# A change to a kernel

A Trainium2 kernel in Tile for eight cores. Each change is traced through the code before it is run; then its result is given, and at the end why.

## The inputs

From the reference program:

~~~python
kernel_name = 'mk_seq_postln_d1_jaxref_r4_0ec9a3'
~~~

The reference program's inputs, by name, type and shape, before any split over the cores:

~~~text
L0_attn_hidden_states: bfloat16 [4, 1024, 512]
L0_attn_Wq: bfloat16 [512, 512]
L0_attn_Wk: bfloat16 [512, 512]
L0_attn_Wv: bfloat16 [512, 512]
L0_attn_Wo: bfloat16 [512, 512]
L0_attn_learnable_bias: bfloat16 [32, 256]
L0_attn_softmax_offset: bfloat16 [32]
L0_ffn_weight: bfloat16 [512, 512]
L0_ffn_bias: bfloat16 [512]
~~~

## The kernel

This version passes the check below. Lines that stand in the diff are not repeated here, as marked.

~~~python
import numpy as np
import ml_dtypes
import concourse.bass as bass
import concourse.tile as tile
from concourse import mybir
F32 = mybir.dt.float32
BF = mybir.dt.bfloat16
U32 = mybir.dt.uint32
ACT = mybir.ActivationFunctionType
ALU = mybir.AluOpType
AX = mybir.AxisListType
# ... lines 12 to 23 stand in the diff
    half = HD // 2
    inv = 1.0 / 10000.0 ** (np.arange(half, dtype=np.float32) / half)
    fr = np.outer(np.arange(S, dtype=np.float32), inv.astype(np.float32))
    c, s = np.cos(fr), np.sin(fr)
    p = np.arange(128) % HD
    cos = c[:, p % half].T
    sin = (np.where(p < half, -1.0, 1.0)[None, :] * s[:, p % half]).T
    cs = np.stack([cos, sin], axis=1)
# ... lines 32 to 41 stand in the diff
    wq, wk, wv, wo = (ins["L0_attn_W" + c] for c in "qkvo")
# ... lines 43 to 67 stand in the diff
        lbt = ctile([H, 256], BF, "lbt")
# ... lines 69 to 118 stand in the diff
        nc.sync.dma_start(out=wfr[:], in_=wf[:, :])
        fbias = ctile([128, 512], BF, "fbias")
# ... lines 121 to 139 stand in the diff
                out=am[:], in_=src.rearrange("p (g k) -> p g k", k=32), axis=AX.X,
                op=ALU.max, apply_absolute_value=True,
            )
            nc.vector.tensor_scalar_max(am[:], am[:], 1.1754943508222875e-38)
            sc = pool.tile([P, 16], F32, name="q_sc")
            nc.vector.tensor_scalar(
                out=sc[:].bitcast(U32), in0=am[:].bitcast(U32), scalar1=0x7F800000,
                scalar2=None, op0=ALU.bitwise_and,
            )
            s4 = pool.tile([P, 16], F32, name="q_s4")
            hi = pool.tile([P, 16], F32, name="q_hi")
            lo = pool.tile([P, 16], F32, name="q_lo")
            nc.vector.tensor_scalar_mul(s4[:], sc[:], 0.25)
            nc.vector.tensor_scalar_mul(hi[:], sc[:], 1.5)
            nc.vector.tensor_scalar_mul(lo[:], sc[:], -1.5)
            e = pool.tile([P, 512], F32, name="q_e")
            nc.vector.tensor_scalar(
                out=e[:].bitcast(U32), in0=src.bitcast(U32), scalar1=0x7F800000,
                scalar2=None, op0=ALU.bitwise_and,
            )
            g = lambda ap: ap.rearrange("p (g k) -> p g k", k=32)
            b = lambda ap: ap.unsqueeze(2).to_broadcast([P, 16, 32])
            nc.vector.tensor_tensor(out=g(e[:]), in0=g(e[:]), in1=b(s4[:]), op=ALU.max)
            r = pool.tile([P, 512], F32, name="q_r")
            C = 1.5 * 2.0**22
            nc.vector.scalar_tensor_tensor(out=r[:], in0=e[:], scalar=C, in1=src, op0=ALU.mult, op1=ALU.add)
            nc.vector.scalar_tensor_tensor(out=r[:], in0=e[:], scalar=-C, in1=r[:], op0=ALU.mult, op1=ALU.add)
            nc.vector.tensor_tensor(out=g(r[:]), in0=g(r[:]), in1=b(hi[:]), op=ALU.min)
            nc.vector.tensor_tensor(out=g(outt), in0=g(r[:]), in1=b(lo[:]), op=ALU.max)
        wfT = ctile([128, 8, 4, 64], BF, "wfT")
        def ffn_weight():
            wff = wk2.tile([64, 512], F32, name="x1")
            nc.gpsimd.tensor_copy(wff[:], wfr[:])
            wfq = wk2.tile([64, 512], BF, name="aq")
            quant(wff[:], wfq[:], wk2, 64)
            yield
            wfT_m = ctile([128, 4, 64], BF, "wfT_m")
            pt = ps_m.tile([128, 4, 64], BF, name="misc")
            for k in range(4):
                nc.tensor.transpose(pt[:, k, :], wfq[:, 128 * k : 128 * k + 128], ident[0:64, 0:64])
            nc.vector.tensor_copy(wfT_m[:], pt[:])
            with tc.collective(replica_groups=GROUPS, shared_outs=[wfT[:]], sems=1) as cc:
                (recv,) = cc.sems
                inc = cc.remote_dma_broadcast_einops(
                    wfT[:].rearrange("p s k n -> p s (k n)"),
# ... lines 185 to 381 stand in the diff
            mv = wk2.tile([128, 2], F32, name="bmv")
            nc.vector.bn_aggr(mv[:], st[:])
            ve = wk2.tile([128, 1], F32, name="ve")
            nc.gpsimd.tensor_scalar_add(ve[:], mv[:, 1:2], 1e-5)
            rs = wk2.tile([128, 1], F32, name="rs")
            nc.gpsimd.tensor_tensor(out=rs[:], in0=ve[:], in1=mhalf[:], op=ALU.pow)
# ... lines 388 to 394 stand in the diff
            y = wk2.tile([128, 512], F32, name="y")
            nc.vector.tensor_tensor(out=y[:], in0=ps[:], in1=xq[:, t, :], op=ALU.add)
            x1 = wk2.tile([128, 512], F32, name="x1")
            layernorm(y, x1[:])
            yield
            z = wk2.tile([128, 512], F32, name="z")
            nc.gpsimd.tensor_tensor(out=z[:], in0=x1[:], in1=fbias[:], op=ALU.add)
            a = wk2.tile([128, 512], BF, name="aq")
            quant(x1[:], a[:], wk2, 128)
            yield
            pt = ps_m.tile([128, 4, 128], BF, name="misc")
            for k in range(4):
                nc.tensor.transpose(pt[:, k, :], a[:, 128 * k : 128 * k + 128], ident)
            aT = wk2.tile([128, 4, 128], BF, name="aT")
            nc.vector.tensor_copy(aT[:], pt[:])
            ps = ps_m.tile([128, 512], F32, name="misc")
            for k in range(4):
                nc.tensor.matmul(ps[:], lhsT=aT[:, k, :], rhs=wfT[:, :, k, :], start=(k == 0), stop=(k == 3))
            y2 = wk2.tile([128, 512], F32, name="y2")
            nc.vector.tensor_tensor(out=y2[:], in0=ps[:], in1=z[:], op=ALU.add)
            yield
            mine = wk2.tile([128, 512], BF, name="mine")
            layernorm(y2, mine[:])
            every = wk2.tile([128, 8, 512], BF, name="every")
            with tc.collective(replica_groups=GROUPS, shared_outs=[every[:]], sems=1) as cc:
# ... lines 420 to 450 stand in the diff
~~~

## The check

Each version is built for the chip and then run in the instruction-level simulator with its race detector on. The run must end, and the outputs must be finite and agree with the reference within bounds. A version can fail by a data race, a semaphore race, a deadlock, NaN or inf, wrong values, a read of memory that it has not written, or a refusal by the build. The simulator fills memory that was never written with NaN and refuses most reads of bytes that still belong to an earlier tile. Tile gives a tile its slot at its first write; tiles of one tag take their slots in the order in which the code first writes them, while other ready work may be reordered; a deadlock over slots is found when the kernel is built.

## Change 1, to the kernel above

~~~diff
--- before.py
+++ after.py
@@ -12,12 +12,18 @@
 GROUPS = [list(range(8))]
 S = 1024
 D = 512
-H = 32
+H = 16
 HD = 16
 NT = 4
+S_BUFS, O_BUFS, M_BUFS = 3, 1, 1
 def input_shard_spec():
     return {
         "L0_attn_hidden_states": (("core_a", "core_b"), None, None),
+        "L0_attn_Wq": ("hbm", None),
+        "L0_attn_Wk": ("hbm", None),
+        "L0_attn_Wv": ("hbm", None),
+        "L0_attn_learnable_bias": ("hbm", None),
+        "L0_attn_softmax_offset": ("hbm",),
         "L0_ffn_weight": (("core_a", "core_b", "hbm"), None),
     }
 def _tables():
@@ -32,10 +38,12 @@
     ident = np.eye(128)
     swap = np.zeros((128, 128))
     swap[np.arange(128), np.arange(128) ^ 8] = 1.0
-    mats = np.stack([ident, swap], axis=1)
-    bf = ml_dtypes.bfloat16
-    csr = cs.reshape(128, 2, 8, 128)[:, :, :, ::-1].reshape(128, 2, S)
-    return np.ascontiguousarray(csr).astype(bf), np.ascontiguousarray(mats).astype(bf)
+    mats = np.stack([ident, swap, ident[::-1]], axis=1)
+    mask = np.zeros((128, 8, 128))
+    for h in range(8):
+        mask[16 * h : 16 * h + 16, h, :] = 1.0
+    f = lambda a: np.ascontiguousarray(a).astype(ml_dtypes.bfloat16)
+    return f(cs), f(mats), f(mask)
 def kernel(tc: tile.TileContext, ins: dict, outs: list) -> None:
     nc = tc.nc
     x = ins["L0_attn_hidden_states"]
@@ -43,25 +51,23 @@
     lb, off = ins["L0_attn_learnable_bias"], ins["L0_attn_softmax_offset"]
     wf, fb = ins["L0_ffn_weight"], ins["L0_ffn_bias"]
     out = outs[0]
-    csr_np, mats_np = _tables()
-    csr_d = nc.inline_tensor(csr_np, name="roper")
-    qm_np = np.zeros((128, 2), np.float32)
-    pp = np.arange(128) % 32
-    qm_np[:, 0] = np.where(pp < 16, 0.25, 0.0)
-    qm_np[:, 1] = np.where(pp >= 16, 0.25, 0.0)
-    qm_d = nc.inline_tensor(qm_np, name="qm_tab")
+    cs_np, mats_np, mask_np = _tables()
+    cs_d = nc.inline_tensor(cs_np, name="rope_tab")
     mats_d = nc.inline_tensor(mats_np, name="mats_tab")
+    mask_d = nc.inline_tensor(mask_np, name="mask_tab")
     pid = nc.partition_id()
     par = pid % 2
+    bat = pid // 2
     from contextlib import ExitStack
     with ExitStack() as ctx:
         cst = ctx.enter_context(tc.sbuf_pool(name="cst", bufs=1))
         wk2 = ctx.enter_context(tc.sbuf_pool(name="wk2", bufs=2))
-        wk3 = ctx.enter_context(tc.sbuf_pool(name="wk3", bufs=3))
-        ps_s = ctx.enter_context(tc.psum_pool(name="ps_s", bufs=2))
-        ps_o = ctx.enter_context(tc.psum_pool(name="ps_o", bufs=2))
-        ps_m = ctx.enter_context(tc.psum_pool(name="ps_m", bufs=2))
-        dram = nc.dram_tensor("epad_d", [H, 704], BF)
+        ppool = ctx.enter_context(tc.sbuf_pool(name="ppool", bufs=8))
+        ps_s = ctx.enter_context(tc.psum_pool(name="ps_s", bufs=S_BUFS))
+        ps_o = ctx.enter_context(tc.psum_pool(name="ps_o", bufs=O_BUFS))
+        ps_m = ctx.enter_context(tc.psum_pool(name="ps_m", bufs=M_BUFS))
+        ROWL = 512
+        epad = nc.dram_tensor("epad_d", [H, ROWL], BF)
         def ctile(shape, dt, name):
             return cst.tile(shape, dt, name=name)
         xr = x[0]
@@ -69,50 +75,45 @@
         nc.scalar.dma_start(out=lbt[:], in_=lb[:, :])
         offb = ctile([128, H], BF, "offb")
         nc.scalar.dma_start(out=offb[:], in_=off[:].unsqueeze(0).to_broadcast([128, H]))
-        qmask = ctile([128, 2], F32, "qmask")
-        nc.scalar.dma_start(out=qmask[:], in_=qm_d[:, :])
-        wkT = ctile([128, 4, 512], BF, "wkT")
-        wqT = ctile([128, 4, 512], BF, "wqT")
-        wvT = ctile([128, 4, 512], BF, "wvT")
+        wkT = ctile([128, 4, 256], BF, "wkT")
+        wqT = ctile([128, 4, 256], BF, "wqT")
+        wvT = ctile([128, 4, 256], BF, "wvT")
         woT = ctile([128, 4, 512], BF, "woT")
         xT = [ctile([128, 4, 256], BF, f"xT{t}") for t in range(NT)]
         cs = ctile([128, 2, S], BF, "cs")
-        mats = ctile([128, 2, 128], BF, "mats")
-        ident, swap = mats[:, 0, :], mats[:, 1, :]
+        mats = ctile([128, 3, 128], BF, "mats")
+        mask = ctile([128, 8, 128], BF, "mask")
+        ident, swap, flip = mats[:, 0, :], mats[:, 1, :], mats[:, 2, :]
         nc.sync.dma_start_transpose(out=xT[0][:], in_=xr[0:256, :])
         nc.sync.dma_start_transpose(out=wkT[:], in_=wk[:, :])
         nc.scalar.dma_start(out=mats[:], in_=mats_d[:, :, :])
-        nc.scalar.dma_start(out=cs[:], in_=csr_d[:, :, :])
+        nc.scalar.dma_start(out=cs[:, :, 0:256], in_=cs_d[:, :, 0:256])
         nc.sync.dma_start_transpose(out=wqT[:], in_=wq[:, :])
+        nc.scalar.dma_start(out=mask[:], in_=mask_d[:, :, :])
         nc.sync.dma_start_transpose(out=wvT[:], in_=wv[:, :])
         warm = ctile([128, 512], BF, "warm")
         nc.gpsimd.memset(warm[:], 0.0)
         wps = ps_s.tile([128, 2, 512], F32, name="S")
         for i in range(9):
             nc.tensor.matmul(wps[:, i % 2, :], lhsT=warm[:, 0:128], rhs=warm[:], start=True, stop=True)
-        ROWL = 640
         ev = ctile([H, ROWL], BF, "ev")
-        nc.vector.memset(ev[:, 0:191], 0.0)
-        nc.vector.memset(ev[:, 447:ROWL], 1.0)
-        nc.scalar.activation(ev[:, 191:447], lbt[:], ACT.Exp)
+        nc.vector.memset(ev[:, 0:128], 1.0)
+        nc.vector.memset(ev[:, 384:ROWL], 0.0)
+        nc.scalar.activation(ev[:, 128:384], lbt[:, ::-1], ACT.Exp)
         expoff = ctile([128, H], F32, "expoff")
         nc.scalar.activation(expoff[:], offb[:], ACT.Exp)
-        epad = dram
-        nc.sync.dma_start(out=epad[:, bass.ds((1 - par) * 64, ROWL)], in_=ev[:])
+        nc.scalar.dma_start(out=epad[:, :], in_=ev[:])
         eb = ctile([128, H, 384], BF, "eb")
         for h0 in range(0, H, 8):
             base = epad[:, :]
-            ebr = wk2.tile([128, 8, 320], BF, name="ebr")
-            nc.gpsimd.dma_start(
-                out=ebr[:],
-                in_=bass.AP(tensor=base.tensor, offset=base.offset + h0 * 704 + 128,
-                            ap=[[1, 128], [704, 8], [1, 320]]),
+            nc.scalar.dma_start(
+                out=eb[:, h0 : h0 + 8, :],
+                in_=bass.AP(tensor=base.tensor, offset=base.offset + h0 * ROWL,
+                            ap=[[1, 128], [ROWL, 8], [1, 384]]),
             )
-            ev6 = eb[:, h0 : h0 + 8, :].rearrange("p h (d u r) -> p h d u r", u=2, r=64)
-            for d in range(3):
-                for u in range(2):
-                    nc.gpsimd.tensor_copy(ev6[:, :, d, u, :], ebr[:, :, 128 * d : 128 * d + 64])
-        for t in range(1, NT):
+        nc.sync.dma_start_transpose(out=xT[1][:], in_=xr[256:512, :])
+        nc.sync.dma_start(out=cs[:, :, 256:S], in_=cs_d[:, :, 256:S])
+        for t in range(2, NT):
             nc.sync.dma_start_transpose(out=xT[t][:], in_=xr[256 * t : 256 * t + 256, :])
         nc.sync.dma_start_transpose(out=woT[:], in_=wo[:, :])
         wfr = ctile([64, 512], BF, "wfr")
@@ -121,19 +122,10 @@
         nc.sync.dma_start(out=fbias[:], in_=fb[:].unsqueeze(0).to_broadcast([128, 512]))
         xq = ctile([128, NT, 512], BF, "xq")
         for t in range(NT):
-            for a in range(2):
-                src = xr[128 * (2 * t + a) : 128 * (2 * t + a) + 128, :]
-                nc.sync.dma_start(
-                    out=xq[64 * a : 64 * a + 64, t, :], in_=src[bass.ds(par * 64, 64), :]
-                )
+            src = xr[256 * t : 256 * t + 256, :]
+            nc.sync.dma_start(out=xq[:, t, :], in_=src[bass.ds(par * 128, 128), :])
         mhalf = ctile([128, 1], F32, "mhalf")
         nc.vector.memset(mhalf[:], -0.5)
-        csq = ctile([128, 2, NT, 128], BF, "csq")
-        for i in range(2):
-            nc.vector.tensor_copy(
-                csq[:, i].rearrange("p t (a r) -> p (t a) r", r=64),
-                cs[:, i].rearrange("p (n q) -> p n q", q=128)[:, :, bass.ds((1 - par) * 64, 64)][:, :, ::-1],
-            )
         def quant(src, outt, pool, P):
             am = pool.tile([P, 16], F32, name="q_am")
             nc.vector.tensor_reduce(
@@ -185,197 +177,152 @@
                     wfT_m[:].rearrange("p k n -> p (k n)"), remote_sem=recv, repeat="R p f -> S p R f")
                 cc.wait_inc(recv, inc, acquire=[wfT[:]])
             yield
-        NP = 6
-        pt0 = [ctile([128, 4, 256], BF, f"pz{i}") for i in range(2)]
-        pbd = [ctile([128, 2, 512], BF, f"pb{i}") for i in range(NP)]
-        for tz in pt0 + pbd:
-            nc.gpsimd.memset(tz[:, :, 0:64], 0.0)
-        kT = [ctile([128, 4, 256], BF, f"kT{t}") for t in range(NT)]
-        qT = [[ctile([128, 4, 128], BF, f"qT{t}_{e}") for e in range(2)] for t in range(NT)]
-        V = [ctile([128, H, 17], BF, f"V{j}") for j in range(8)]
-        for j in range(8):
-            nc.gpsimd.memset(V[j][:, :, 16:17], 1.0)
-        def rope(t, ps, cosv, sinv, c, outs_):
-            kb = wk2.tile([128, 512], BF, name="kb")
-            nc.scalar.copy(kb[:], ps)
-            ps2 = ps_m.tile([128, 512], F32, name="misc")
-            nc.tensor.matmul(ps2[:], lhsT=swap, rhs=kb[:], start=True, stop=True)
-            m1 = wk2.tile([128, 512], BF, name="m1")
-            m2 = wk2.tile([128, 512], BF, name="m2")
-            v = lambda t_: t_[:].rearrange("p (c r) -> p c r", c=c)
-            eng = nc.vector if t < 2 else nc.gpsimd
-            eng.tensor_tensor(out=v(m1), in0=v(kb), in1=cosv, op=ALU.mult)
-            nc.vector.tensor_tensor(out=v(m2), in0=v(ps2), in1=sinv, op=ALU.mult)
-            eng.tensor_tensor(out=outs_, in0=v(m1), in1=v(m2), op=ALU.add)
+        kT = [ctile([128, 2, 256], BF, f"kT{t}") for t in range(NT)]
+        qm = [ctile([128, 2, 8, 128], BF, f"qm{n}") for n in range(8)]
+        for n in range(2, 8):
+            nc.gpsimd.memset(qm[n][:], 0.0)
+        V = [ctile([128, 2, H, 17], BF, f"V{t}") for t in range(NT)]
+        for t in range(NT):
+            nc.gpsimd.memset(V[t][:, :, :, 16:17], 1.0)
         def proj(t):
             if t == 0:
                 sa = ps_s.tile([128, 2, 512], F32, name="S")
-                sb = ps_s.tile([128, 2, 512], F32, name="S")
-                pss = iter([sa[:, 0, :], sa[:, 1, :], sb[:, 0, :], sb[:, 1, :]])
+                pss = iter([sa[:, 0, :], sa[:, 1, :]])
             def mps():
                 if t == 0:
                     r = next(pss, None)
                     if r is not None:
                         return r
                 return ps_m.tile([128, 512], F32, name="misc")[:]
-            xTr = wk2.tile([128, 4, 256], BF, name="xTr")
-            ceng = nc.vector if t == 0 else nc.gpsimd
-            for a in range(2):
-                ceng.tensor_copy(
-                    xTr[:, :, 128 * a : 128 * a + 128], xT[t][:, :, 128 * a : 128 * a + 128][:, :, ::-1])
-            xqT = wk2.tile([128, 4, 2, 64], BF, name="xqT")
-            nc.vector.tensor_copy(
-                xqT[:],
-                xT[t][:].rearrange("p k (n q) -> p k n q", q=128)[:, :, :, bass.ds(par * 64, 64)],
-            )
-            yield
-            def kproj(cp):
+            csv = [cs[:, i : i + 1, 256 * t : 256 * t + 256].to_broadcast([128, 2, 256]) for i in range(2)]
+            def project(wT):
                 ps = mps()
-                for c2 in range(2):
-                    c = 2 * cp + c2
+                for c in range(2):
                     for k in range(4):
                         nc.tensor.matmul(
-                            ps[:, 256 * c2 : 256 * c2 + 256],
-                            lhsT=wkT[:, k, 128 * c : 128 * c + 128],
-                            rhs=xTr[:, k, :], start=(k == 0), stop=(k == 3),
-                        )
-                tb = lambda i: cs[:, i : i + 1, 256 * t : 256 * t + 256].to_broadcast([128, 2, 256])
-                rope(t, ps, tb(0), tb(1), 2, kT[t][:, 2 * cp : 2 * cp + 2, :])
-            def qproj():
-                ps = mps()
-                for c in range(4):
-                    for k in range(4):
-                        nc.tensor.matmul(
-                            ps[:, 128 * c : 128 * c + 128],
-                            lhsT=wqT[:, k, 128 * c : 128 * c + 128],
-                            rhs=xqT[:, k, :, :].rearrange("p a r -> p (a r)"), start=(k == 0), stop=(k == 3),
-                        )
-                qr = wk2.tile([128, 4, 128], BF, name="qr")
-                tb = lambda i: csq[:, i, t : t + 1, :].to_broadcast([128, 4, 128])
-                rope(t, ps, tb(0), tb(1), 4, qr[:])
-                for e in range(2):
-                    nc.vector.tensor_scalar_mul(qT[t][e][:], qr[:], qmask[:, e : e + 1])
-            def vproj(j):
-                ps = mps()
+                            ps[:, 256 * c : 256 * c + 256], lhsT=wT[:, k, 128 * c : 128 * c + 128],
+                            rhs=xT[t][:, k, :], start=(k == 0), stop=(k == 3))
+                    if c == 0:
+                        yield None
+                kb = wk2.tile([128, 2, 256], BF, name="kb")
+                nc.scalar.copy(kb[:].rearrange("p c r -> p (c r)"), ps)
+                if t == 0:
+                    nc.tensor.matmul(ps, lhsT=swap, rhs=kb[:].rearrange("p c r -> p (c r)"), start=True, stop=True)
+                    sw = ps.rearrange("p (c r) -> p c r", c=2)
+                else:
+                    sw_t = wk2.tile([128, 2, 256], BF, name="ksw")
+                    for g in range(16):
+                        q = g ^ 1
+                        nc.sync.dma_start(out=sw_t[8 * g : 8 * g + 8], in_=kb[8 * q : 8 * q + 8])
+                    sw = sw_t[:]
+                yield kb, sw
+            def rope(kb, sw, dst):
+                m1 = wk2.tile([128, 2, 256], BF, name="m1")
+                m2 = wk2.tile([128, 2, 256], BF, name="m2")
+                eng = nc.vector if t == 0 else nc.gpsimd
+                eng.tensor_tensor(out=m1[:], in0=kb[:], in1=csv[0], op=ALU.mult)
+                nc.vector.tensor_tensor(out=m2[:], in0=sw, in1=csv[1], op=ALU.mult)
+                nc.vector.tensor_tensor(out=dst, in0=m1[:], in1=m2[:], op=ALU.add)
+            for kv in project(wqT):
+                if kv is None:
+                    yield
+            qk_, qs_ = kv
+            yield
+            for kv in project(wkT):
+                if kv is None:
+                    yield
+            kk_, ks_ = kv
+            yield
+            qr = wk2.tile([128, 2, 2, 128], BF, name="qr")
+            rope(qk_, qs_, qr[:].rearrange("p c a r -> p c (a r)"))
+            rope(kk_, ks_, kT[t][:])
+            for a in range(2):
+                n = 2 * t + a
+                nc.vector.tensor_tensor(
+                    out=qm[n][:], in0=qr[:, :, a, ::-1].unsqueeze(2).to_broadcast([128, 2, 8, 128]),
+                    in1=mask[:].unsqueeze(1).to_broadcast([128, 2, 8, 128]), op=ALU.mult)
+            yield
+            ps = mps()
+            for a in range(2):
                 for k in range(4):
                     nc.tensor.matmul(
-                        ps, lhsT=xTr[:, k, 128 * (j % 2) : 128 * (j % 2) + 128],
-                        rhs=wvT[:, k, :], start=(k == 0), stop=(k == 3),
-                    )
-                vsrc = ps.rearrange("p (h d) -> p h d", d=16)
-                if t < 2:
-                    nc.scalar.copy(V[j][:, :, 0:16], vsrc)
-                else:
-                    nc.vector.tensor_copy(V[j][:, :, 0:16], vsrc)
-            kproj(0)
-            yield
-            qproj()
-            yield
-            vproj(2 * t)
-            yield
-            vproj(2 * t + 1)
-            yield
-            kproj(1)
-            yield
-        def qk(dst, ch, rg, e, t, jb, n0, nn):
-            nc.tensor.matmul(
-                dst,
-                lhsT=kT[jb // 2][32 * rg : 32 * rg + 32, ch, 128 * (jb % 2) : 128 * (jb % 2) + 128],
-                rhs=qT[t][e][32 * rg : 32 * rg + 32, ch, 64 * n0 : 64 * n0 + 64 * nn],
-                start=True, stop=True,
-            )
-        cnt = [0, 0]
-        attnTs = [ctile([128, 4, 128], BF, f"attnT{t}") for t in range(NT)]
-        den_all = ctile([128, NT, H], F32, "den_all")
-        def attention(t):
-            attn = wk2.tile([128, 512], BF, name="attn")
-            attnT = attnTs[t]
-            for half in range(2):
-                O = ps_o.tile([128, 16, 17], F32, name="O")
-                for ch in (2 * half, 2 * half + 1):
-                    def pv(hl, slots):
-                        for i, (ap, jb) in enumerate(slots):
-                            nc.tensor.matmul(
-                                O[:, hl % 16, :], lhsT=ap, rhs=V[jb][:, hl, :],
-                                start=(i == 0), stop=(i == len(slots) - 1),
-                            )
-                    if t == 0:
-                        for g in range(2):
-                            st = ps_s.tile([128, 2, 512], F32, name="S")
-                            for e in range(2):
-                                for b in range(2):
-                                    qk(st[:, b, 192 * e : 192 * e + 64], ch, 2 * g + b, e, 0, 1, 1, 1)
-                                    qk(st[:, b, 192 * e + 64 : 192 * e + 192], ch, 2 * g + b, e, 0, 0, 0, 2)
-                            P = pt0[cnt[0] % 2]
-                            cnt[0] += 1
-                            nc.scalar.activation(
-                                P[:, :, 64:256].rearrange("p (b e) c -> p b e c", e=2),
-                                st[:, :, 0:384].rearrange("p b (e c) -> p b e c", e=2), ACT.Exp)
-                            h0 = 8 * ch + 4 * g
-                            nc.vector.tensor_tensor(
-                                out=P[:, :, 64:256], in0=P[:, :, 64:256],
-                                in1=eb[:, h0 : h0 + 4, 0:192], op=ALU.mult)
-                            for b in range(2):
-                                for e in range(2):
-                                    i = 2 * b + e
-                                    pv(h0 + i, [(P[:, i, 0:128], 1), (P[:, i, 128:256], 0)])
-                            yield
-                        continue
-                    rest = {}
-                    for g in range(2):
-                        if t == 2:
-                            st = ps_s.tile([128, 2, 512], F32, name="S")
-                            for e in range(2):
-                                for b in range(2):
-                                    for i, jb in enumerate((1, 0)):
-                                        qk(st[:, b, 256 * e + 128 * i : 256 * e + 128 * i + 128], ch, 2 * g + b, e, t, jb, 0, 2)
-                            R = wk3.tile([128, 2, 512], BF, name="R")
-                            nc.scalar.activation(R[:], st[:], ACT.Exp)
-                            for b in range(2):
-                                for e in range(2):
-                                    rest[2 * g + b, e] = [(R[:, b, 256 * e + 128 * i : 256 * e + 128 * i + 128], jb) for i, jb in enumerate((1, 0))]
-                        for e in range(2):
-                            if t == 3:
-                                st = ps_s.tile([128, 2, 512], F32, name="S")
-                                for b in range(2):
-                                    for i, jb in enumerate((3, 2, 1, 0)):
-                                        qk(st[:, b, 128 * i : 128 * i + 128], ch, 2 * g + b, e, t, jb, 0, 2)
-                                R = wk3.tile([128, 2, 512], BF, name="R")
-                                nc.scalar.activation(R[:], st[:], ACT.Exp)
-                                for b in range(2):
-                                    rest[2 * g + b, e] = [(R[:, b, 128 * i : 128 * i + 128], jb) for i, jb in enumerate((3, 2, 1, 0))]
-                            st = ps_s.tile([128, 2, 512], F32, name="S")
-                            for b in range(2):
-                                rg = 2 * g + b
-                                qk(st[:, b, 0:64], ch, rg, e, t, 2 * t + 1, 1, 1)
-                                for i, jb in enumerate((2 * t, 2 * t - 1, 2 * t - 2)):
-                                    qk(st[:, b, 64 + 128 * i : 192 + 128 * i], ch, rg, e, t, jb, 0, 2)
-                            P = pbd[cnt[1] % NP]
-                            cnt[1] += 1
-                            nc.scalar.activation(P[:, :, 64:512], st[:, :, 0:448], ACT.Exp)
-                            h0 = 8 * ch + 4 * g + e
-                            nc.vector.tensor_tensor(
-                                out=P[:, :, 64:448], in0=P[:, :, 64:448],
-                                in1=eb[:, h0 : h0 + 3 : 2, :], op=ALU.mult)
-                            for b in range(2):
-                                rg = 2 * g + b
-                                slots = rest.get((rg, e), []) + [
-                                    (P[:, b, 128 * i : 128 * i + 128], jb)
-                                    for i, jb in enumerate((2 * t + 1, 2 * t, 2 * t - 1, 2 * t - 2))
-                                ]
-                                pv(8 * ch + 2 * rg + e, slots)
-                            yield
-                dn = den_all[:, t, 16 * half : 16 * half + 16]
-                nc.vector.tensor_tensor(out=dn, in0=O[:, :, 16], in1=expoff[:, 16 * half : 16 * half + 16], op=ALU.add)
-                rc = wk2.tile([128, 16], F32, name="rc")
+                        ps[:, 256 * a : 256 * a + 256], lhsT=xT[t][:, k, 128 * a : 128 * a + 128],
+                        rhs=wvT[:, k, :], start=(k == 0), stop=(k == 3))
+            nc.vector.tensor_copy(
+                V[t][:, :, :, 0:16], ps.rearrange("p (a h d) -> p a h d", a=2, d=16))
+            yield
+        den_all = ctile([128, 8, H], F32, "den_all")
+        mine_a = [ctile([128, 2, 2, 128], BF, f"mine_a{t}") for t in range(NT)]
+        every_a = [ctile([128, 8, 512], BF, f"every_a{t}") for t in range(NT)]
+        LAG = 3
+        def tile_units(n):
+            units = [(jb, ch) for jb in range(n, -1, -1) for ch in range(2)]
+            if n == 7:
+                pass
+            return units
+        def attention():
+            pend = []
+            Os = {}
+            def finish(n):
+                O = Os.pop(n)
+                t, a = divmod(n, 2)
+                dn = den_all[:, n, :]
+                nc.vector.tensor_tensor(out=dn, in0=O[:, :, 16], in1=expoff[:], op=ALU.add)
+                rc = wk2.tile([128, H], F32, name="rc")
                 nc.vector.reciprocal(rc[:], dn)
+                attn = wk2.tile([128, 256], BF, name="attn")
                 nc.vector.tensor_tensor(
-                    out=attn[:, 256 * half : 256 * half + 256].rearrange("p (h d) -> p h d", d=16),
-                    in0=O[:, :, 0:16], in1=rc[:].unsqueeze(2).to_broadcast([128, 16, 16]), op=ALU.mult)
-                pt = ps_m.tile([128, 2, 128], BF, name="misc")
+                    out=attn[:].rearrange("p (h d) -> p h d", d=16),
+                    in0=O[:, :, 0:16], in1=rc[:].unsqueeze(2).to_broadcast([128, H, 16]), op=ALU.mult)
+                pt = ps_m.tile([128, 2, 128], F32, name="misc")
                 for k in range(2):
-                    nc.tensor.transpose(pt[:, k, :], attn[:, 256 * half + 128 * k : 256 * half + 128 * k + 128], ident)
-                nc.vector.tensor_copy(attnT[:, 2 * half : 2 * half + 2, :], pt[:])
+                    nc.tensor.matmul(pt[:, k, :], lhsT=attn[:, 128 * k : 128 * k + 128], rhs=flip,
+                                     start=True, stop=True)
+                nc.vector.tensor_copy(mine_a[t][:, a], pt[:])
+                if a == 1:
+                    exchange(t)
+            def pv():
+                n, jb, ch, P, first, last = pend.pop(0)
+                if first and ch == 0:
+                    Os[n] = ps_o.tile([128, H, 17], F32, name="O")
+                O = Os[n]
+                for h in range(8):
+                    nc.tensor.matmul(
+                        O[:, 8 * ch + h, :], lhsT=P[:, h, :], rhs=V[jb // 2][:, jb % 2, 8 * ch + h, :],
+                        start=first and ch == 0 and h == 0, stop=last and ch == 1 and h == 7)
+                if last and ch == 1:
+                    finish(n)
+            for n in range(8):
+                us = tile_units(n)
+                for i, (jb, ch) in enumerate(us):
+                    st = ps_s.tile([128, 2, 512], F32, name="S")
+                    for b in range(2):
+                        nc.tensor.matmul(
+                            st[:, b, :], lhsT=kT[jb // 2][:, ch, 128 * (jb % 2) : 128 * (jb % 2) + 128],
+                            rhs=qm[n][:, ch, 4 * b : 4 * b + 4, :].rearrange("p h r -> p (h r)"),
+                            start=True, stop=True)
+                    P = ppool.tile([128, 8, 128], BF, name="P")
+                    nc.scalar.activation(
+                        P[:].rearrange("p h r -> p (h r)"), st[:].rearrange("p b c -> p (b c)"), ACT.Exp, scale=0.25)
+                    dn = n - jb
+                    if dn < 3:
+                        nc.vector.tensor_tensor(
+                            out=P[:], in0=P[:], in1=eb[:, 8 * ch : 8 * ch + 8, 128 * (2 - dn) : 128 * (2 - dn) + 128],
+                            op=ALU.mult)
+                    pend.append((n, jb, ch, P, i < 2, i >= len(us) - 2))
+                    if len(pend) > LAG:
+                        pv()
+                    yield n
+            while pend:
+                pv()
+            yield 8
+        def exchange(t):
+            with tc.collective(replica_groups=GROUPS, shared_outs=[every_a[t][:]], sems=1) as cc:
+                (recv,) = cc.sems
+                inc = cc.remote_dma_broadcast_einops(
+                    every_a[t][:], mine_a[t][:].rearrange("p a c r -> p (a c r)"),
+                    remote_sem=recv, repeat="R p f -> S p R f")
+                cc.wait_inc(recv, inc, acquire=[every_a[t][:]])
         def layernorm(y, o):
             st = wk2.tile([128, 6], F32, name="bst")
             nc.vector.bn_stats(st[:], y[:])
@@ -388,7 +335,10 @@
             nc.vector.tensor_scalar(out=o, in0=y[:], scalar1=mv[:, 0:1], scalar2=rs[:],
                                     op0=ALU.subtract, op1=ALU.mult)
         def post(t):
-            attnT = attnTs[t]
+            attnT = wk2.tile([128, 4, 128], BF, name="attnT")
+            nc.vector.tensor_copy(
+                attnT[:].rearrange("p (s c) r -> p s (c r)", s=2),
+                every_a[t][:].rearrange("p s (a f) -> p (s a) f", a=2)[:, bass.ds(4 * bat + par, 2, 2), :])
             ps = ps_m.tile([128, 512], F32, name="misc")
             for k in range(4):
                 nc.tensor.matmul(ps[:], lhsT=attnT[:, k, :], rhs=woT[:, k, :], start=(k == 0), stop=(k == 3))
@@ -420,31 +370,31 @@
                 (recv,) = cc.sems
                 inc = cc.remote_dma_broadcast_einops(every[:], mine[:], remote_sem=recv, repeat="R p f -> S p R f")
                 cc.wait_inc(recv, inc, acquire=[every[:]])
-            for a_ in range(2):
-                n = 2 * t + a_
-                for b in range(4):
-                    dst = out[b, 128 * n : 128 * n + 128, :].rearrange("(q r) c -> r q c", q=2)
-                    eng = nc.sync if b % 2 else nc.scalar
-                    eng.dma_start(out=dst, in_=every[64 * a_ : 64 * a_ + 64, 2 * b : 2 * b + 2, :])
-        def run(main, *sides):
-            n_main = {0: 8, 1: 16, 2: 16, 3: 16}[main[1]]
-            steps = []
-            for g, n in sides:
-                steps += [g] * n
-            done = 0
-            for i, _ in enumerate(main[0]):
-                want = (i + 1) * len(steps) // n_main
-                while done < want:
-                    next(steps[done], None)
-                    done += 1
-            for g, _ in sides:
-                for _ in g:
-                    pass
-        for _ in proj(0):
-            pass
-        run((attention(0), 0), (proj(1), 6), (ffn_weight(), 2))
-        run((attention(1), 1), (post(0), 4), (proj(2), 6))
-        run((attention(2), 2), (proj(3), 6), (post(1), 4))
-        run((attention(3), 3), (post(2), 4))
-        for _ in post(3):
-            pass
+            for b in range(4):
+                dst = out[b, 256 * t : 256 * t + 256, :].rearrange("(s p) c -> p s c", s=2)
+                eng = nc.sync if b % 2 else nc.scalar
+                eng.dma_start(out=dst, in_=every[:, 2 * b : 2 * b + 2, :])
+        def drain(g):
+            for _ in g:
+                pass
+        drain(proj(0))
+        sides = {0: [proj(1)], 1: [proj(2), ffn_weight(), post(0)], 2: [proj(3), post(1)], 3: [post(2)]}
+        nsteps = {0: 5, 1: 11, 2: 9, 3: 4}
+        cur, done, cnt, queue = -1, 0, 0, []
+        for n in attention():
+            t = n // 2
+            if t != cur:
+                for g in queue:
+                    drain(g)
+                cur, done, cnt = t, 0, 0
+                queue = list(sides.get(t, []))
+                continue
+            cnt += 1
+            total = 8 * t + 6
+            want = -(-cnt * nsteps[t] // total)
+            while done < want and queue:
+                if next(queue[0], "end") == "end":
+                    queue.pop(0)
+                    continue
+                done += 1
+        drain(post(3))
~~~

### Trace

1. Hunks in order.
   - Constants: `H` goes 32 to 16, with bufs `S_BUFS, O_BUFS, M_BUFS = 3, 1, 1`. Wq, Wk, Wv, bias and offset are sharded over `hbm`.
   - Tables: `mats` gains a reversed identity, and a head `mask` is added.
   - Pools: wk3 goes and `ppool` (8) comes. `epad` rows become 512.
   - Setup DMAs: `cs` is split, and `eb` is loaded straight from `epad`.
   - `xq` takes 128 rows per core, and `csq` goes.
   - `proj`: q and k are rotated together, by a swap matmul (t=0) or 16 DMAs, and `qm[n]` is masked per head.
   - `attention()`: one generator over n=0..7 with `pend` and `LAG = 3`; `exchange(t)` fills `every_a[t]`.
   - `post` reads `every_a[t]`, the output layout changes, and the driver loop is new.

2. PSUM space. S takes 3 × 2 banks, O is 16·17·4 = 1088 B (one bank), and misc is one bank. That is 8 of 8 banks, so it fits.

3. SBUF space in bytes.
   - cst: the small tables, weights, xT, cs, mask, warm, ev and expoff reach 28000. eb 12288, wfr and fbias 2048, xq 4096, mhalf 32, wfT and wfT_m 4608, kT 4096, qm 32768, V 4352, den_all 512, mine_a 4096 and every_a 32768 bring it to 129664.
   - wk2 is 30720 × 2 = 61440, and ppool is 8 × 2048 = 16384.
   - The total is 207488. The Trainium skill's SBUF page leaves about 208 KiB (212992) per partition after the descriptor scratch, so about 5.5 KB is spare.

4. Bias table. `eb[p,h,x] = ev[h, p+x]`, with largest index 127+383 = 510 < 512. With reversed queries, the distance is d = 128·dn+127−r−p and the index is 383−d. At d=0 it meets bias entry 0 through `lbt[:, ::-1]`; d<0 lands at 384 and above (zeros); d>255 lands below 128 (ones). For dn≥3, d is at least 257, so skipping the multiply is right.

5. O accumulation. Could the 16 heads in one bank clear each other? `start=first and ch == 0 and h == 0` sets the clear once, on the first matmul of the bank. The others find their bits clear, overwrite disjoint columns, and later units add. The PSUM page gives exactly this as a working idiom.

6. Un-reversal and exchange layout. `rhs=flip` restores token order on the free axis. `bass.ds(4 * bat + par, 2, 2)` picks slots (2·bat+s)·2+par for s=0,1, at most 13+2 = 15 of 16. Feature chunks 2s+c match `woT`. The output row 256t+128s+p matches `xq`'s rows.

7. Misc with one slot. `project` yields after c=0 with its `ps` half filled, and `finish` may then ask for `pt` under the same tag. Is that a cycle? The remaining c=1 matmuls and the `nc.scalar.copy` to `kb` need only weights, xT and a kb slot, none of which depends on `pt`. Other ready work may be moved ahead, so the slot frees. No cycle is found.

8. RoPE. For t=0 the swap matmul overwrites `ps` after `kb` has been copied out. For t>0, `kb[8 * q : 8 * q + 8]` with q = g^1 is the same p^8 swap. Two kb slots hold q and k together, and both are released by the two rope calls.

9. Who writes `every_a[t]` before `post(t)` reads it? The only writer is `exchange(t)`, called by `finish(n)` for odd n, from `pv()`, when the last unit of n is popped.
   - With `if len(pend) > LAG: pv()`, three units remain after each push in steady state. The last unit of n=5 is therefore popped three pushes after its own.
   - Pushing n=6, i=0 pops the third-last unit of n=5; i=1 pops the second-last; i=2 pops the last, with `last and ch == 1`. So `finish(5)` and `exchange(2)` are traced inside i=2.

10. The driver at the same moment.
   - The yield of n=6, i=0 gives t=3 ≠ cur=2: older sides are drained, `queue` becomes `[post(2)]`, and the loop continues.
   - The yield of i=1 gives cnt=1, total = 8·3+6 = 30 and want = ceil(1·4/30) = 1. Then `next(queue[0], "end")` runs the first part of `post(2)`.
   - That part begins with `nc.vector.tensor_copy(attnT..., every_a[t]...)` with t=2. At this point nothing has written `every_a[2]`: `exchange(2)` comes one unit later, and `mine_a[2][:, 1]` is not filled either.

11. Does anything else order or fill it? `every_a` is a `ctile` with no memset. Each t has its own tile name, so no earlier write covers it. Dependencies follow traced accesses, so a writer traced later cannot become the producer of this read; it would only be ordered after it. The read has no writer at all.

12. Do the other posts share this?
   - At t=1, `exchange(0)` is traced at n=2, i=2. `queue` is proj(2) (six yields), then ffn_weight, then post(0), so post(0) starts well after i=2.
   - At t=2, proj(3) stands before post(1) in the same way.
   - `post(3)` runs after `while pend: pv()`, hence after `exchange(3)`.
   Only t=3, whose queue has no proj in front, is exposed.

13. Weighing. The read of `every_a[2]` before any write is fixed by trace order and is certain on every schedule. Layout, space, accumulation and slots close. The forecast is a read of never-written memory: a tile without a slot or contents, which is caught before the NaN can matter. A build refusal of the same read is the nearest alternative.

Verdict before the run: it reads memory that it has not written, or goes out of bounds (chance of passing: 4 in 100).

### Result

The version read memory that it had not written, or went out of bounds.

~~~text
concourse.bass_interp.WorkerFailure: Worker process crashed during simulation: 3 (exit code 1), 7 (exit code 1)
Worker 3 raised RuntimeError: Attempt to read data for sbuf tensor every_a2_213 (id: 51) accessed memory that's uninitialized
(The other workers' errors are in this exception's `raised`, and on stderr.)
~~~

## Trying a fix

Steps 9 to 11 found it: `every_a2_213`, read uninitialized by worker 3, is `every_a[2]`, read by `post(2)` at n=6, i=1, one unit before `exchange(2)`. The driver must hold `post(2)` until that exchange is traced; step 12 clears the other posts.

~~~diff
--- before.py
+++ after.py
@@ -392,4 +392,6 @@
             cnt += 1
             total = 8 * t + 6
+            if t == 3 and cnt < LAG:
+                continue
             want = -(-cnt * nsteps[t] // total)
             while done < want and queue:
~~~

`post(2)` now starts at n=6, i=3, where `cnt` is 3 and `want` is 1, after `exchange(2)` at i=2. Earlier phases keep their rounding, which t=0 needs so that five steps fill `qm[2]` before n=2. No space is added and no misc tile of `post` is held over a yield. The risk left is a race or wrong values hidden behind the first error. Chance of passing: 77 in 100.

The patched version passed the check.

By the code, the guard skips `cnt` 1 and 2, so `post(2)` begins at `cnt` 3, behind `exchange(2)`; the pass agrees with this. That cures the fault in the simulator; the patched version was not run on a chip. It traces the first part of `post(2)` two units later than before, where one unit would have been enough. The guard names t=3 literally, so another phase whose queue loses its `proj` could need it too, depending on what still stands before its `post`.

## Why change 1 failed

The rule that decides the case: a read traced before the only writer gets no dependency on it. As used here, `cc.wait_inc` executes nothing by itself; it declares the count, and of this core's accesses to the buffers in `acquire=` only the later ones wait for it.

The original kernel had no lag and no exchange of attention outputs; each `attention(t)` finished before `post(t)` was queued.

A chip would be exposed too: nothing holds the copy for the count, so stale SBUF bytes could flow through `post(2)` into `out` (not run).

The trace in hindsight. The forecast was right, by the true cause. Steps 9 and 10 decided it. Recounted, both hold.

Step 13 is false in "a tile without a slot or contents": the build went through and the simulator named a placed tensor; only the contents were missing.

The patched version passed with space, PSUM, misc slots, bias table and exchange layout unchanged, so no fault of theirs was hidden behind the first as far as this check sees. `post(0)`, `post(1)` and `post(3)` needed no change.

To carry over. When a change makes a producer run some units behind a generator and interleaves its consumer by a step count, count at which yield the producer is traced and at which the consumer first is, above all for a phase with no other work queued ahead of the consumer.
